# A change to a kernel

A Trainium2 kernel in raw Bass. Each change is traced through the code before it is run; then its result is given, and at the end why.

## The inputs

The reference program's inputs, by name, type and shape:

~~~text
x: float32 [6250, 256]
src: int32 [100000]
dst: int32 [100000]
edge_attr_256: float32 [100000, 256]
edge_attr_64: float32 [100000, 64]
edge_weight: float32 [100000]
L0_gnn_W: float32 [256, 256]
L0_gnn_att_src: float32 [4, 64]
L0_gnn_att_dst: float32 [4, 64]
L0_gnn_bias: float32 [256]
L0_gnn_prelu_a: float32 [1]
L1_gnn_W1: float32 [256, 256]
L1_gnn_b1: float32 [256]
L1_gnn_W2: float32 [256, 256]
L1_gnn_b2: float32 [256]
L1_gnn_gamma: float32 [256]
L1_gnn_beta: float32 [256]
L2_gnn_W: float32 [256, 256]
L2_gnn_b: float32 [256]
L3_gnn_Wq: float32 [256, 256]
L3_gnn_bq: float32 [256]
L3_gnn_Wk: float32 [256, 256]
L3_gnn_bk: float32 [256]
L3_gnn_Wv: float32 [256, 256]
L3_gnn_bv: float32 [256]
L3_gnn_We: float32 [64, 32]
L3_gnn_be: float32 [32]
L3_gnn_Wo: float32 [256, 256]
L3_gnn_bo: float32 [256]
L3_gnn_ln1_g: float32 [256]
L3_gnn_ln1_b: float32 [256]
L3_gnn_ln2_g: float32 [256]
L3_gnn_ln2_b: float32 [256]
L3_gnn_W1: float32 [256, 1024]
L3_gnn_b1: float32 [1024]
L3_gnn_W2: float32 [1024, 256]
L3_gnn_b2: float32 [256]
L3_gnn_alpha: float32 [1]
L3_gnn_beta: float32 [1]
~~~

## The kernel

This version passes the check below. Parts that the changes do not touch are left out, as marked.

~~~python
import numpy as np
from contextlib import ExitStack, contextmanager
import concourse.bass as bass
from concourse import mybir
F32 = mybir.dt.float32
I32 = mybir.dt.int32
BF16 = mybir.dt.bfloat16
ALU = mybir.AluOpType
ACT = mybir.ActivationFunctionType
AX = mybir.AxisListType
P = 128
N = 6250
E = 100000
D = 256
NODE_TILES = -(-N // P)
EDGE_TILES = -(-E // P)
NT = 50
NP = NT * P
SPARE_ROW = NODE_TILES * P
GROUP = 4
RING = 4
STEPS = -(-(EDGE_TILES + NODE_TILES - 1) // (GROUP * RING)) * GROUP * RING
# ... lines 23 to 25 left out
EA_TILES = STEPS - (NODE_TILES - 1)
# ... lines 27 to 46 left out
    def tick(self, ins):
        ins.then_inc(self.sem, 1)
        self.n += 1
        return ins
    def wait(self):
        self.eng.wait_ge(self.sem, self.base + self.n)
    def then(self, ins):
        self.tick(ins)
        self.wait()
def long_loop(eng, start, end):
    return eng.bass.Fori(start, end, engines=bass.OrderedEngineSet([eng.engine]), hint_back_edge=True)
# ... lines 58 to 69 left out
def one_ahead(eng, nc, table, top, ahead, now, depth=1):
    def one_pass(it, last):
        steps = None
        if table is not None:
            steps = load_indices(nc, eng, table, it * (RING * GROUP), RING * GROUP, top)
# ... lines 75 to 86 left out
def load_indices(nc, eng, row, at, count, top):
    _, values = nc.values_load_multi_w_load_instructions(
        row[0:1, bass.ds(at, count)], engines=[eng.engine], min_val=0, max_val=top,
        skip_runtime_bounds_check_because="step tables are built in range by prepare()")
    return values
class Shared:
    pass
def allocate(nc, ctx):
    k = Shared()
    def sb(name, shape, dt=F32):
        return ctx.enter_context(nc.sbuf_tensor(name, shape, dt))
# ... lines 98 to 102 left out
    k.src_idx = sb("src_idx", [P, STEPS], I32)
    k.src = sb("src_f", [P, STEPS])
    k.dloc = sb("dloc", [P, STEPS])
    k.keep = sb("keep", [P, STEPS])
# ... lines 107 to 110 left out
    k.step_j = sb("step_j", [1, STEPS], I32)
    k.step_i = sb("step_i", [1, STEPS], I32)
    k.psum = ctx.enter_context(nc.psum_tensor("psum", [P, 8, 512], F32))
    k.ones16 = sb("ones16", [1, P], BF16)
# ... lines 115 to 126 left out
BANKS = 2
NODE_PASSES = NT // (2 * PAIRS)
# ... lines 129 to 152 left out
def transpose_pair(pe, psum_bank, rows, ident, halves=2):
    for t in range(2):
        for h in range(halves):
            at = (t * halves + h) * P
            ins = pe.transpose(psum_bank[:, at:at + P], rows[:, t, h * P:(h + 1) * P], ident)
    return ins
def prepare(nc, k, src, dst, weight, gcn_bias, x, w, att_src, att_dst, bias):
    with ExitStack() as ctx:
        def sb(name, shape, dt=F32):
            return ctx.enter_context(nc.sbuf_tensor(name, shape, dt))
        sem = ctx.enter_context(semaphores(nc))
        raw = sb("p_raw", [P, 2, SEL_TILES, P], I32)
        spare = k.acc[:].rearrange("p t w -> p (t w)")
        tiles = spare[:, 0:SEL_TILES * 3 * P].rearrange("p (c a l) -> p c a l", c=SEL_TILES, a=3)
        spare = spare[:, SEL_TILES * 3 * P:]
        step_i32 = sb("p_step_i32", [P, STEPS], I32)
        lane_i32 = sb("p_lane_i32", [P, 1], I32)
        step = sb("p_step", [P, STEPS])
        ones = sb("p_ones", [P, P])
        bound = sb("p_bound", [P, NODE_TILES])
        below = sb("p_below", [P, SEL_TILES, NODE_TILES])
        last = sb("p_last", [NODE_TILES, 1])
        left = sb("p_left", [NODE_TILES, STEPS])
# ... lines 176 to 200 left out
        select_ready, slots_ready = sem("p_select_ready"), sem("p_slots_ready")
# ... lines 202 to 215 left out
        rest = sb("n0_rest", [P, NT, 4])
        parts = sem("n0_parts")
# ... lines 218 to 225 left out
        NOPEN = NODE_TILES - 1
# ... lines 227 to 275 left out
        def _(act):
            act.dma_start(bias_row[:], gcn_bias.partition_broadcast(P)).then_inc(bias_landed, 16)
            act.wait_ge(bias_landed, 16)
            for half in k.gcn[1].rearrange("(h t p) d -> h p t d", h=2, p=P):
                act.dma_start(half, bias_row[:].unsqueeze(1).to_broadcast([P, NT // 2, D])).then_inc(table_out, 16)
            act.wait_ge(zeroed, 1)
            for table in k.gcn[2:]:
                for half in table.rearrange("(h t p) d -> h p t d", h=2, p=P):
                    act.dma_start(half, zero[:].unsqueeze(1).to_broadcast([P, NT // 2, D])).then_inc(table_out, 16)
# ... lines 285 to 293 left out
        def _(dve):
            ch = Chain(dve, dve_done)
            ch.tick(dve.memset(ones[:], 1.0))
            ch.tick(dve.memset(k.ones16[:], 1.0))
            ch.tick(dve.memset(dlocbuf[:], 0.0))
            ch.tick(dve.memset(rowbuf[:, SEL_TILES - 1, :, :], 0.0))
            ch.tick(dve.memset(k.keep[:, 0:1], 0.0))
# ... lines 301 to 304 left out
            ch.tick(dve.tensor_scalar(bound[:], step[:, 0:NODE_TILES], float(P), float(P), ALU.mult, ALU.add))
            for c in range(SEL_TILES):
                ch.tick(dve.tensor_scalar(lanes[:, c:c + 1], k.lane[:], float(P * c), None, ALU.add))
# ... lines 308 to 316 left out
            for a, lane in enumerate((0, P - 1)):
                ch.tick(dve.tensor_scalar(lane_is[:, a:a + 1], k.lane[:], float(lane), None, ALU.is_equal))
# ... lines 319 to 322 left out
            ch.tick(dve.tensor_scalar(pick[:, 3, :], k.iota[:], float(P - 1), lane_is[:, 0:1], ALU.is_equal, ALU.mult))
            ch.tick(dve.tensor_scalar(k.anti[:], k.iota[:], k.lane[:, 0:1], float(P - 1), ALU.add, ALU.is_equal))
# ... lines 325 to 336 left out
            ch.then(dve.tensor_tensor(last[:], ps[0:NODE_TILES, 0, 0:1], k.lane[0:NODE_TILES, :], ALU.add))
            dve.tensor_scalar(left[:], step[0:NODE_TILES, :], last[:, 0:1], None, ALU.is_gt).then_inc(left_ready, 1)
# ... lines 339 to 341 left out
            ch.tick(dve.tensor_scalar(jcol[:, 0:SEL_TILES - 1], ps[:, 3, 0:SEL_TILES - 1], float(P), None, ALU.mult))
            ch.tick(dve.tensor_scalar(jcol[0:LAST_ROWS, SEL_TILES - 1:SEL_TILES],
                                        ps[0:LAST_ROWS, 3, SEL_TILES - 1:SEL_TILES], float(P), None, ALU.mult))
            ch.wait()
            ch.tick(dve.tensor_copy(k.step_j[:], jrow[0:1, :]))
            ch.tick(dve.tensor_tensor(k.keep[:, 1:STEPS], jrow[:, 1:STEPS], jrow[:, 0:STEPS - 1], ALU.is_equal))
            ch.then(dve.tensor_tensor(irow[:], step[:], jrow[:], ALU.subtract))
# ... lines 349 to 352 left out
            dve.wait_ge(slots_ready, 1)
            for h in range(2):
# ... lines 355 to 357 left out
                ch.tick(dve.scalar_tensor_tensor(out=k.dloc[:, at], in0=jrow[:, at], scalar=-float(P),
# ... lines 359 to 363 left out
            ch.then(dve.tensor_scalar(k.last_gap[:], k.dloc[:], float(P - 1), -BIG, ALU.is_gt, ALU.mult))
# ... lines 365 to 377 left out
            for c in range(SEL_TILES):
                rows = P if c < SEL_TILES - 1 else LAST_ROWS
                dve.wait_ge(rows_ready, c + 1)
                bank = ps[0:rows, 6 + c % 2, 0:2 * P]
                ch.tick(dve.tensor_copy(rowbuf[0:rows, c, :, :], bank.rearrange("p (a l) -> p a l", a=2)))
                ch.tick(dve.tensor_scalar(dlocbuf[0:rows, c, :], bank[:, P:2 * P], jcol[0:rows, c:c + 1], None,
                                          ALU.subtract))
# ... lines 385 to 388 left out
            ch.then(dve.tensor_scalar(flat(above[:]), flat(dlocbuf[:]), float(P - 1), -BIG, ALU.is_gt, ALU.mult))
# ... lines 390 to 407 left out
            for it in passes(dve, NODE_PASSES):
                for b in range(PAIRS):
# ... lines 410 to 413 left out
                    dve.tensor_copy(k.att[:, bass.ds(2 * m, 2), :], hp[:, :, D:WC]).then_inc(parts, 1)
# ... lines 415 to 417 left out
            ch = Chain(dve, parts, NT // 2)
            ch.wait()
            ch.then(dve.tensor_copy(k.att16[:, :, :, 0], k.att[:, :, 4:8]))
            ch.then(dve.tensor_tensor(rest[:], k.att[:, :, 4:8], k.att16[:, :, :, 0], ALU.subtract))
            ch.then(dve.tensor_copy(k.att16[:, :, :, 1], rest[:]))
            ch.then(dve.tensor_tensor(k.att16[:, :, :, 2], rest[:], k.att16[:, :, :, 1], ALU.subtract))
        @block.tensor
        def _(pe):
# ... lines 426 to 428 left out
            for c in range(SEL_TILES):
                ins = pe.matmul(ps[0:NODE_TILES, 0, 0:1], below[:, c, :], ones[:, 0:1],
# ... lines 431 to 448 left out
            ins.then_inc(slots_ready, 1)
# ... lines 450 to 484 left out
def gat_edges(nc, k):
    H = 4
    SB = P // H
    BLOCKS = STEPS // SB
    GB = SB // GROUP
# ... lines 490 to 494 left out
    with ExitStack() as ctx:
        def sb(name, shape, dt=F32):
            return ctx.enter_context(nc.sbuf_tensor(name, shape, dt))
        sem = ctx.enter_context(semaphores(nc))
        idx = [sb(f"e0_idx{u}", [P, SB], I32) for u in range(2)]
        rows = [sb(f"e0_rows{u}", [P, SB, W]) for u in range(2)]
        drow = [sb(f"e0_drow{q}", [P, GROUP * P], BF16) for q in range(RING)]
        spread = [sb(f"e0_spread{b}", [P, GROUP * P], BF16) for b in range(2)]
        onehot = [sb(f"e0_onehot{b}", [P, GROUP, P]) for b in range(2)]
# ... lines 504 to 512 left out
        first = [sb(f"e0_first{u}", [P, 1]) for u in range(2)]
# ... lines 514 to 531 left out
        def _(sp):
            sp.wait_ge(cleared, SETUP)
            for it in ends_apart(sp, ROUNDS):
                for u in range(2):
# ... lines 536 to 540 left out
                    for a in range(2):
                        at = n * SB if a == 0 else (STEPS - SB) - n * SB
                        for to, row, lo in ((join, a, 1), (gap, 2 + a, 0)):
                            sp.dma_start(to[u][0:1, a, :, lo:lo + SB],
                                         k.rows_link[row:row + 1, bass.ds(at, SB)].unsqueeze(1)
                                         .to_broadcast([1, H, SB])).then_inc(tables_landed[u], 16)
# ... lines 547 to 552 left out
        def _(pool):
            pool.memset(k.acc[:, NT // 2:NT, :], 0.0).then_inc(half_cleared, 1)
# ... lines 555 to 599 left out
        def _(pe):
# ... lines 601 to 611 left out
            def block_steps(n, half):
                return load_indices(nc, pe, k.step_j, n * SB + half * 16, 16, NODE_TILES - 1)
            def add_up(n, u, q):
# ... lines 615 to 617 left out
                for s in range(GROUP):
                    pe.wait_ge(added, n * NADD + q * GROUP + s + (3 if q else 1))
                    pe.matmul(k.psum[:, s, 0:W], onehot[q % 2][:, s, :], rows[u][:, q * GROUP + s, :],
# ... lines 621 to 658 left out
        def _(dve):
# ... lines 660 to 664 left out
            setup.tick(dve.memset(k.acc[:, 0:NT // 2, :], 0.0))
# ... lines 666 to 671 left out
            def spread_group(n, u, q):
# ... lines 673 to 675 left out
                if q == 0:
                    dve.tensor_scalar(first[u][:], drow[0][:, 0:1], k.lane[:, 0:1], None, ALU.is_equal)
# ... lines 678 to 681 left out
            def mark(n, q):
                wait_if_any(dve, summed, n * SB + (q - 1) * GROUP + 2 * SB)
                one_hot(dve, k, onehot[q % 2], n * GB + q).then_inc(onehot_ready, 1)
            def weigh(n, u, q):
# ... lines 686 to 690 left out
                dve.tensor_tensor(half, half, w.unsqueeze(3).to_broadcast([P, GROUP, H // 2, D // H]), ALU.mult
                                  ).then_inc(weighed, 1)
            def rescale(n, j):
                at = k.acc[:, bass.ds(j, 1), :].rearrange("p o w -> p (o w)")
                dve.wait_ge(added, n * NADD + GROUP)
                dve.tensor_tensor(at[:, 0:D].rearrange("p (h c) -> p h c", h=H),
                                  at[:, 0:D].rearrange("p (h c) -> p h c", h=H),
                                  scale[:].unsqueeze(2).to_broadcast([P, H, D // H]), ALU.mult).then_inc(added, 1)
                dve.tensor_tensor(at[:, D:D + H], at[:, D:D + H], scale[:], ALU.mult).then_inc(added, 1)
            def add_group(n, q, js):
                for s in range(GROUP):
                    st = q * GROUP + s
                    dve.wait_ge(summed, n * SB + st + 1 + 2 * SB)
                    dve.wait_ge(added, n * NADD + 2 + st + GROUP)
                    at = k.acc[:, bass.ds(js[st % 16], 1), :].rearrange("p o w -> p (o w)")
                    dve.tensor_tensor(at, at, k.psum[:, s, 0:W], ALU.add).then_inc(added, 1)
            def block_steps(n, half):
                return load_indices(nc, dve, k.step_j, n * SB + half * 16, 16, NODE_TILES - 1)
# ... lines 709 to 723 left out
            def link_steps(n, u, ch):
# ... lines 725 to 732 left out
                ch.then(dve.tensor_tensor(step_down[:], far[u][:, 0, :, 0], far[u][:, 1, ::-1, SB], ALU.subtract))
                dve.tensor_scalar(step_down[:], step_down[:], 0.0, None, ALU.min).then_inc(step_ready, 1)
            def find_top(n, u, ch):
                dve.wait_ge(back_ready, n + 1)
                steps = bass.ds(n * SB, SB)
                wide = lambda t: t[:, steps].unsqueeze(1).to_broadcast([P, H, SB])
                per_head = lambda t: t.rearrange("p (h s) -> p h s", h=H)
                ch.tick(dve.tensor_tensor(reach[:, 0], per_head(k.psum[:, BACK, P:2 * P]), wide(k.first_gap), ALU.add))
                ch.tick(dve.tensor_scalar(scale[:], k.psum[:, BACK, 3 * P:3 * P + H], -1.0, first[u][:, 0:1],
# ... lines 742 to 750 left out
            for it in ends_apart(dve, ROUNDS):
                for u in range(2):
# ... lines 753 to 756 left out
                    for q in range(GB):
# ... lines 758 to 777 left out
                        if q == 7:
                            dve.tensor_tensor(logit[:], logit[:], top[:], ALU.subtract).then_inc(arg_ready, 1)
# ... lines 780 to 798 left out
def one_hot(dve, k, out, g):
    return dve.tensor_tensor(out[:], k.iota[:].unsqueeze(1).to_broadcast([P, GROUP, P]),
                             k.dloc[:, bass.ds(g * GROUP, GROUP)].unsqueeze(2).to_broadcast([P, GROUP, P]),
# ... lines 802 to 804 left out
def over_tiles(row, width=D):
    return row.unsqueeze(1).to_broadcast([P, 2, width])
# ... lines 807 to 813 left out
        ins = dve.bn_aggr(mean_var[:, t, :], stats[:, t, :])
    ins.then_inc(var_ready, 1)
def norm_apply(dve, ch, out, value, mean_var, std):
    ch.then(dve.reciprocal(std[:], std[:]))
    for t in range(2):
        ch.tick(dve.tensor_scalar(out[:, t, :], value[:, t, :], mean_var[:, t, 0:1], std[:, t:t + 1],
                                    ALU.subtract, ALU.mult))
# ... lines 821 to 823 left out
    ch.then(dve.scalar_tensor_tensor(out=shift[:], in0=mean_var[:, :, 0], scalar=-1.0, in1=std[:],
                                     op0=ALU.mult, op1=ALU.mult))
def norm_rows(act, out, value, std, shift):
    for t in range(2):
        ins = act.activation(out[:, t, :], value[:, t, :], ACT.Identity, bias=shift[:, t:t + 1], scale=std[:, t:t + 1])
    return ins
def gat_finish(nc, k, x, slope):
    H = 4
    with ExitStack() as ctx:
        def sb(name, shape, dt=F32):
            return ctx.enter_context(nc.sbuf_tensor(name, shape, dt))
        sem = ctx.enter_context(semaphores(nc))
        own = sb("n1_own", [P, NT, H])
        top = sb("n1_top", [P, NT, H])
        scaled = sb("n1_scaled", [P, NT, H])
        den = sb("n1_den", [P, NT, H])
# ... lines 840 to 859 left out
        def per_head(table, m):
            return table[:, bass.ds(2 * m, 2), :].unsqueeze(3).to_broadcast([P, 2, H, D // H])
# ... lines 862 to 871 left out
        def _(pool):
            for m in range(NT // 2):
                pool.wait_ge(out_ready, m + 1 + CREDIT)
                pool.dma_start(pair(k.x1, m), k.acc[:, 2 * m:2 * m + 2, 0:D]).then_inc(stored, 16)
            pool.wait_ge(stored, 16 * (NT // 2))
        @block.scalar
        def _(act):
# ... lines 879 to 894 left out
            def norm(it, b):
                m = it * PAIRS + b
                act.wait_ge(scale_ready, m + 1)
                for t in range(2):
                    ins = act.activation(k.acc[:, bass.ds(2 * m + t, 1), 0:D].rearrange("p o d -> p (o d)"),
# ... lines 900 to 904 left out
        def _(dve):
# ... lines 906 to 908 left out
            ch.then(dve.memset(k.acc[:, NODE_TILES:NT, :], 0.0))
            maxima, weights = (k.acc[:, :, D + a * H:D + (a + 1) * H] for a in (1, 0))
            flag = k.acc[:, :, D + 2 * H:D + 2 * H + 1].to_broadcast([P, NT, H])
# ... lines 912 to 917 left out
            ch.then(dve.tensor_tensor(scaled[:], scaled[:], top[:], ALU.subtract))
            dve.tensor_tensor(own[:], own[:], top[:], ALU.subtract).then_inc(diff_ready, 1)
# ... lines 920 to 928 left out
            def weigh_sums(it, b):
# ... lines 930 to 932 left out
                for t in range(2):
                    a = scaled[:, bass.ds(2 * m + t, 1), :].rearrange("p o h -> p (o h)")
                    ch.tick(dve.tensor_tensor(
                        y[b][:, t].rearrange("p (h c) -> p h c", h=H),
                        k.acc[:, bass.ds(2 * m + t, 1), 0:D].rearrange("p o (h c) -> p (o h) c", h=H),
                        a.unsqueeze(2).to_broadcast([P, H, D // H]), ALU.mult))
# ... lines 939 to 950 left out
                norm_stats(dve, ch, y[b], stats[b], mean_var[b], var_ready)
                assert ch.n == 9
            def scale(it, b):
                m = it * PAIRS + b
                ch = Chain(dve, norm_chain, m * 2)
                dve.wait_ge(std_ready, m + 1)
                norm_scale(dve, ch, mean_var[b], std[b], shift[b])
                dve.sem_inc(scale_ready, 1)
                assert ch.n == 2
            staged([(1, weigh_sums), (2, scale), (1, combine)])(dve)
def gin_edges(nc, k, src_cols, edge_attr):
    ROUND = 10
    BATCH = 5
    RING_TILES = 2 * ROUND * GROUP
    GROUPS = STEPS // GROUP
    TILE_GROUPS = EA_TILES // GROUP
    STALE = -(-(NODE_TILES - 1) // GROUP)
    BATCHES = 2 * ROUND // BATCH
    with ExitStack() as ctx:
        def sb(name, shape, dt=F32):
            return ctx.enter_context(nc.sbuf_tensor(name, shape, dt))
        sem = ctx.enter_context(semaphores(nc))
        tile_src = sb("g_tile_src", [P, TILE_COLS], I32)
        idx = sb("g_idx", [P, BATCHES * BATCH * GROUP], I32)
        rows = sb("g_rows", [P, RING_TILES, D])
# ... lines 976 to 983 stand in the diff
            sem(f"g_{n}") for n in ("src_landed", "slots_ready", "slot_chain", "idx_ready", "passed", "moved", "added",
                                    "msg_ready"))
        onehot_ready, summed, stepped = (sem(f"g_{n}") for n in ("onehot_ready", "summed", "stepped"))
        block = ctx.enter_context(nc.Block())
        parts = k.psum[:].rearrange("p b (t d) -> p (b t) d", d=D)
        def walk(eng):
            for r in (0, 1):
                yield r, r
            with eng.Fori(1, 9) as t:
                with eng.Fori(0, 2) as h:
                    yield t * 2 + h, h
            for r in (18, 19, 20):
                yield r, r % 2
        class Group:
            def __init__(self, r, h, q):
                if q >= ROUND:
                    r, h, q = r + 1, h * -1 + 1, q - ROUND
                self.r, self.q, self.g = r, q, r * ROUND + q
                self.slot = h * (ROUND * GROUP) + q * GROUP
                self.has_tiles = not isinstance(r, int) or self.g < TILE_GROUPS
                self.live = not isinstance(r, int) or self.g < GROUPS
        def tiles_of(at):
            return rows[:, bass.ds(at.slot, GROUP), :].rearrange("p s d -> p (s d)")
        @block.sync
        def _(sp):
            sp.dma_start(tile_src[:], src_cols).then_inc(src_landed, 16)
            def load(r, q):
                g = r * ROUND + q
                wait_if_any(sp, moved, g - BATCH + 1)
# ... lines 1013 to 1035 left out
        def _(act):
# ... lines 1037 to 1039 left out
            def move_group(at):
                act.wait_ge(attr_landed[at.q % BATCH], (at.r * 2 + at.q // BATCH + 1) * 16)
                act.wait_ge(added, at.g + 1)
                act.copy(flat(k.psum[:, 4 + 2 * (at.q % 2):6 + 2 * (at.q % 2), :]), flat(attr[at.q % BATCH][:])
                         ).then_inc(moved, 1)
            def relu_group(at):
                act.wait_ge(added, at.g + 1 + 2)
                act.activation(tiles_of(at), tiles_of(at), ACT.Relu).then_inc(msg_ready, 1)
            def next_index(r, h, u):
                for q in range(u * BATCH, (u + 1) * BATCH):
                    act.wait_ge(gathered[q], (r + 1) * (16 * GROUP))
                act.copy(idx[:, bass.ds(h * (ROUND * GROUP) + u * (BATCH * GROUP), BATCH * GROUP)],
                         tile_src[:, bass.ds((r + 2) * (ROUND * GROUP) + u * (BATCH * GROUP), BATCH * GROUP)]
                         ).then_inc(idx_ready, 1)
            move_group(Group(0, 0, 0))
            move_group(Group(0, 0, 1))
            relu_group(Group(0, 0, 0))
            for r, h in walk(act):
                for q in range(ROUND):
                    if not Group(r, h, q).live:
                        continue
                    if Group(r, h, q + 2).has_tiles:
                        move_group(Group(r, h, q + 2))
                    if Group(r, h, q + 1).has_tiles:
                        relu_group(Group(r, h, q + 1))
                    if q % BATCH == BATCH - 1 and (not isinstance(r, int)
                                                   or ((r + 2) * ROUND + q) * GROUP < EA_TILES):
                        next_index(r, h, q // BATCH)
# ... lines 1068 to 1074 stand in the diff
            for n in range(2, -(-EA_TILES // RING_TILES)):
                ch.then(dve.scalar_tensor_tensor(out=turns[:], in0=k.step_i[:], scalar=float(n * RING_TILES),
# ... lines 1077 to 1089 stand in the diff
            def add_group(at):
                dve.wait_ge(gathered[at.q], (at.r + 1) * (16 * GROUP))
                dve.wait_ge(moved, at.g + 1)
                dve.tensor_tensor(tiles_of(at), flat(k.psum[:, 4 + 2 * (at.q % 2):6 + 2 * (at.q % 2), :]),
# ... lines 1094 to 1103 stand in the diff
                for q in range(ROUND):
                    if not Group(r, h, q).live:
                        continue
                    if Group(r, h, q + 1).live:
                        mark(Group(r, h, q + 1))
# ... lines 1109 to 1116 stand in the diff
            pe.wait_ge(slots_ready, 2)
            for r, h in walk(pe):
                for q in range(ROUND):
                    at = Group(r, h, q)
                    if not at.live:
# ... lines 1122 to 1141 stand in the diff
        for t in range(2):
            at = (h * 2 + t) * P
            ins = pe.transpose(bank[:, at:at + P], rows[:, t, h * P:(h + 1) * P], ident)
    return ins
def gin_nodes(nc, k, w1, b1, w2, b2, gamma, beta, w_next):
    with ExitStack() as ctx:
        def sb(name, shape, dt=F32):
            return ctx.enter_context(nc.sbuf_tensor(name, shape, dt))
        sem = ctx.enter_context(semaphores(nc))
        B = range(PAIRS)
        ws = [sb(f"n2_w{n}", [P, 2, D]) for n in range(3)]
        b1_col, rows3 = sb("n2_b1", [P, 2]), sb("n2_rows", [P, 3, D])
        eps = sb("n2_eps", [P, 1])
        xin = [sb(f"n2_x{b}", [P, 2, D]) for b in B]
        y = [sb(f"n2_y{b}", [P, 2, D]) for b in B]
        out = [sb(f"n2_out{b}", [P, 2, D]) for b in B]
        turned_sb = [sb(f"n2_turned{b}", [P, 2, 2 * P]) for b in B]
        hidden = [sb(f"n2_hidden{b}", [P, 2, 2 * P]) for b in B]
        stats = [sb(f"n2_stats{b}", [P, 2, 6]) for b in B]
        mean_var = [sb(f"n2_mv{b}", [P, 2, 2]) for b in B]
        std = [sb(f"n2_std{b}", [P, 2]) for b in B]
        shift = [sb(f"n2_shift{b}", [P, 2]) for b in B]
        consts = sem("n2_consts")
        landed = [sem(f"n2_landed{b}") for b in B]
        stored = [sem(f"n2_stored{b}") for b in B]
# ... lines 1167 to 1240 left out
        def _(pe):
# ... lines 1242 to 1248 left out
            def turn_z(it, b):
                m = it * PAIRS + b
                pe.wait_ge(z_copied, m + 1)
                turn_pair(pe, k.psum[:, Z_BANK], k.acc[:, 2 * m:2 * m + 2, 0:D], k.ident[:]).then_inc(z_turned, 1)
# ... lines 1253 to 1316 left out
def gcn_edges(nc, k, edge_feat, we):
# ... lines 1318 to 1320 left out
    with ExitStack() as ctx:
        def sb(name, shape, dt=F32):
            return ctx.enter_context(nc.sbuf_tensor(name, shape, dt))
# ... lines 1324 to 1326 left out
        onehot = [spare[:, b * GROUP * P:(b + 1) * GROUP * P].rearrange("p (s l) -> p s l", s=GROUP) for b in range(2)]
# ... lines 1328 to 1342 left out
        before = [sb(f"c_before{b}", [P, GROUP]) for b in range(2)]
        shift = [sb(f"c_shift{q}", [P, GROUP]) for q in range(RING)]
        update = sb("c_update", [P, SLOTS_KEPT, D])
        target = sb("c_target", [P, SLOTS_KEPT], I32)
        slot_at = sb("c_slot_at", [1, STEPS], I32)
        limit = sb("c_limit", [P, 2])
        until = sb("c_until", [P, 2])
        done_at = sb("c_done_at", [1, 2 * P], I32)
# ... lines 1351 to 1368 left out
        def _(sp):
            sp.dma_start(we_sb[:], we).then_inc(we_landed, 16)
            def load_feat(g, q):
                wait_if_any(sp, rows_done, g - RING + 1)
                i = load_indices(nc, sp, k.step_i, g * GROUP, GROUP, EA_TILES - 1)
# ... lines 1374 to 1395 left out
        def _(dve):
# ... lines 1397 to 1402 left out
            ch.tick(dve.tensor_scalar(away, k.src[:], -1.0, float(SPARE_ROW), ALU.mult, ALU.add))
# ... lines 1404 to 1406 left out
            def build(it, q):
# ... lines 1408 to 1411 left out
                one_hot(dve, k, onehot[b], g)
                dve.wait_ge(srow_landed[q], (it + 1) * 16)
                for s in range(GROUP):
                    st = g * GROUP + s
                    dve.tensor_scalar(same[b][:, s, :], srow[q][:, s, :], k.src[:, bass.ds(st, 1)],
                                      k.weight[:, bass.ds(st, 1)], ALU.is_equal, ALU.mult)
                    ch.tick(dve.scalar_tensor_tensor(
                        out=dump[b][:, s, :], in0=srow[q][:, s, :], scalar=k.src[:, bass.ds(st, 1)],
# ... lines 1420 to 1426 left out
            def make_tables():
                ch = Chain(dve, tables)
                ch.tick(dve.memset(one[:], 1.0))
                ch.tick(dve.tensor_scalar(slot_at[:], k.step_i[:], SLOTS_KEPT - 1, None, ALU.bitwise_and))
# ... lines 1431 to 1433 left out
                for n in range(2):
                    ch.tick(dve.tensor_scalar(limit[:, n:n + 1], k.lane[:], float(GROUP),
                                              float(GROUP - 1 + n * GROUP * P), ALU.mult, ALU.add))
                ch.wait()
                for n in range(2):
                    ch.then(dve.scalar_tensor_tensor(out=again, in0=irow, scalar=limit[:, n:n + 1],
                                                     in1=one[:].to_broadcast([P, STEPS]), op0=ALU.is_le, op1=ALU.mult,
# ... lines 1441 to 1447 left out
            def accumulate(it, q, slots):
# ... lines 1449 to 1452 left out
                for s in range(GROUP):
                    st = g * GROUP + s
                    slot = slots[q * GROUP + s]
                    dve.wait_ge(accumulated, st * 2 + 2)
                    dve.tensor_tensor(target[:, bass.ds(slot, 1)], shift[q][:, s:s + 1], k.src[:, bass.ds(st, 1)],
                                      ALU.add).then_inc(accumulated, 1)
                    to = update[:, bass.ds(slot, 1), :].rearrange("p o d -> p (o d)")
                    dve.scalar_tensor_tensor(
                        out=to, in0=to, scalar=again[:, bass.ds(st, 1)],
                        in1=k.psum[:, 2 + 2 * (q % 2) + s // 2, (s % 2) * D:(s % 2 + 1) * D],
                        op0=ALU.mult, op1=ALU.add).then_inc(accumulated, 1)
            def one_pass(it, last):
                slots = load_indices(nc, dve, slot_at, it * (RING * GROUP), RING * GROUP, SLOTS_KEPT - 1)
# ... lines 1466 to 1480 left out
        def _(pe):
# ... lines 1482 to 1490 left out
            def mix_group(it, q):
# ... lines 1492 to 1495 left out
                for s in range(GROUP):
                    ins = pe.matmul(k.psum[:, b, s * P:(s + 1) * P], onehot[b][:, s, :], same[b][:, s, :],
# ... lines 1498 to 1523 left out
            one_ahead(pe, nc, k.step_j, NODE_TILES - 1, mix_group, spread_group)
# ... lines 1525 to 1569 left out
def gcn_nodes(nc, k, gamma, beta, wq, wk, wv, bqkv):
    with ExitStack() as ctx:
        def sb(name, shape, dt=F32):
            return ctx.enter_context(nc.sbuf_tensor(name, shape, dt))
# ... lines 1574 to 1604 left out
        QKV_BANK = 2
# ... lines 1606 to 1659 left out
        def _(pe):
# ... lines 1661 to 1678 left out
            def project(it, b):
# ... lines 1680 to 1682 left out
                for t in range(2):
                    for n in range(3):
                        bank, at = (0, t * D) if n == 0 else (1 + t, (n - 1) * D)
                        bank += QKV_BANK + 3 * (b % BANKS)
                        for h in range(2):
                            ins = pe.matmul(k.psum[:, bank, at:at + D], turned_sb[b % 3][:, h, t * P:(t + 1) * P],
# ... lines 1689 to 1692 left out
        def _(dve):
# ... lines 1694 to 1738 left out
            def keep_rows(it, b):
                m = it * PAIRS + b
                bank = QKV_BANK + 3 * (b % BANKS)
                dve.wait_ge(projected, m + 1)
                dve.wait_ge(b_rows_ready, 1)
                dve.tensor_tensor(k.q[:, bass.ds(2 * m, 2), :], k.psum[:, bank, :].rearrange("p (t d) -> p t d", t=2),
                                  over_tiles(b_rows[:, 0, :]), ALU.add)
                dve.tensor_tensor(kv[b][:], k.psum[:, bank + 1:bank + 3, :],
# ... lines 1747 to 1749 left out
def att_edges(nc, k):
# ... lines 1751 to 1753 left out
    BLOCKS = STEPS // SB
    GB = SB // GROUP
    GROUPS = BLOCKS * GB
    BUFS = 3
# ... lines 1758 to 1768 left out
    with ExitStack() as ctx:
        def sb(name, shape, dt=F32):
            return ctx.enter_context(nc.sbuf_tensor(name, shape, dt))
        sem = ctx.enter_context(semaphores(nc))
        idx = [sb(f"s3_idx{u}", [P, SB], I32) for u in range(BUFS)]
        rows = [sb(f"s3_rows{u}", [P, SB, SLOT]) for u in range(BUFS)]
# ... lines 1775 to 1778 left out
        onehot = [sb(f"s3_onehot{b}", [P, GROUP, P]) for b in range(2)]
# ... lines 1780 to 1782 left out
        first = [sb(f"s3_first{u}", [P, 1]) for u in range(BUFS)]
# ... lines 1784 to 1824 left out
        class Group:
            def __init__(self, n, q, by=0):
                q += by
                self.q = q % GB
                shift = q // GB
                if isinstance(n, int):
                    n += shift
                    self.n, self.u, self.turn = n, n % BUFS, n // BUFS
                    self.live = 0 <= n < BLOCKS
                else:
                    c = n.c + 2 + shift
                    self.n, self.u, self.turn = n.it * BUFS + c, c % BUFS, n.it + c // BUFS
                    self.live = True
                self.g = self.n * GB + self.q
                self.slot = self.u * GB + self.q
                self.b = (self.u * GB + self.q) % 2
                self.steps = slice(self.q * GROUP, (self.q + 1) * GROUP)
# ... lines 1842 to 1844 left out
        def _(sp):
# ... lines 1846 to 1854 left out
            def load_tables(at):
                wait_if_any(sp, back_ready, at.n)
                sp.dma_start(stop[:], k.rows_stop[bass.ds(at.n * SB, SB), :].unsqueeze(0)
                             .to_broadcast([H, SB, P + 1])).then_inc(tables_landed, 16)
                for a in range(2):
                    begin = at.n * SB if a == 0 else (STEPS - SB) - at.n * SB
                    for to, row, lo in ((join, a, 1), (gap, 2 + a, 0)):
                        sp.dma_start(to[a:a + 1, :, lo:lo + SB],
                                     k.rows_link[row:row + 1, bass.ds(begin, SB)].unsqueeze(1)
                                     .to_broadcast([1, H, SB])).then_inc(tables_landed, 16)
# ... lines 1865 to 1876 left out
        def _(pool):
            def gather(at):
# ... lines 1879 to 1882 left out
                for s in range(GROUP):
                    st = at.q * GROUP + s
                    pool.indirect_dma_start(rows[at.u][:, st, 0:2 * D], None, k.kv,
                                            bass.IndirectOffsetOnAxis(ap=idx[at.u][:, st:st + 1], axis=0)
                                            ).then_inc(gathered[at.slot], 16)
            def weigh(at):
# ... lines 1889 to 1891 left out
                pool.tensor_tensor(mine, mine, w.unsqueeze(3).to_broadcast([P, GROUP, ON_POOL, DH]), ALU.mult
# ... lines 1893 to 1902 left out
        def _(act):
# ... lines 1904 to 1906 left out
            def spread_group(at):
# ... lines 1908 to 1912 left out
                if at.q == 0:
                    act.activation(first[at.u][:], off[:, 0:1], ACT.Relu, bias=one[:, 0:1], scale=-1.0)
# ... lines 1915 to 1927 left out
            def mark(at):
                wait_if_any(act, summed, (at.g - 1) * GROUP)
                act.wait_ge(apart_ready, at.g + 1)
                act.activation(flat(onehot[at.b][:]), flat(apart[:]), ACT.Relu, bias=one[:, 0:1], scale=-1.0
# ... lines 1932 to 1976 left out
        def _(pe):
            pe.wait_ge(cleared, SETUP)
            def look_up(at):
                j = load_indices(nc, pe, k.step_j, at.g * GROUP, GROUP, NODE_TILES - 1)
# ... lines 1981 to 1987 left out
            def add_up(at):
# ... lines 1989 to 1992 left out
                for s in range(GROUP):
# ... lines 1994 to 1997 left out
                    pe.matmul(k.psum[:, s, 0:W], onehot[at.b][:, s, :], rows[at.u][:, at.q * GROUP + s, D:SLOT],
# ... lines 1999 to 2007 left out
            def hand_back(at):
                pe.wait_ge(far_ready, at.n + 1)
                steps = bass.ds(at.n * SB, SB)
                wide = lambda t: t[:, steps].unsqueeze(1).to_broadcast([P, H, SB])
# ... lines 2012 to 2035 left out
        def _(dve):
            ch = Chain(dve, cleared)
            ch.tick(dve.memset(k.acc[:, 0:1, 0:D], 0.0))
# ... lines 2039 to 2045 left out
            ch.tick(dve.tensor_scalar(anti[:], k.iota[:], k.lane[:, 0:1], float(P - 1), ALU.add, ALU.is_equal))
            ch.tick(dve.tensor_copy(ident16[:], k.ident[:]))
            for a in range(4):
                ch.tick(dve.tensor_scalar(is_row[:, a:a + 1], k.lane[0:4, :], float(a), None, ALU.is_equal))
# ... lines 2050 to 2058 left out
            def add_features(at):
                dve.wait_ge(gathered[at.slot], (at.turn + 1) * (16 * GROUP))
                to = keys(at).rearrange("p s (h c) -> p s h c", h=H)
                ep = k.psum[:, EP, 0:GROUP * DH].rearrange("p (s c) -> p s c", s=GROUP)
                dve.tensor_tensor(to, to, ep.unsqueeze(2).to_broadcast([P, GROUP, H, DH]), ALU.add).then_inc(ep_added, 1)
# ... lines 2064 to 2072 left out
            def finish_logits(at):
                dve.wait_ge(reduced, at.g + 1)
                w = k.weight[:, bass.ds(at.n * SB, SB)].unsqueeze(1).to_broadcast([P, H, SB])
                dve.scalar_tensor_tensor(out=logit[at.u][:], in0=logit[at.u][:], scalar=float(DH) ** -0.5, in1=w,
# ... lines 2077 to 2097 left out
            def find_top(at):
# ... lines 2099 to 2102 left out
                dve.tensor_scalar(step_down[:], link[:, 0:H], 0.0, first[at.u][:, 0:1], ALU.min, ALU.mult)
            def below_top(at):
                dve.wait_ge(topped, at.n + 1)
                dve.tensor_tensor(logit[at.u][:], logit[at.u][:], top[:], ALU.subtract).then_inc(arg_ready, 1)
            def weigh(at):
# ... lines 2108 to 2110 left out
                dve.tensor_tensor(mine, mine, w.unsqueeze(3).to_broadcast([P, GROUP, OWN, DH]), ALU.mult
                                  ).then_inc(dve_weighed, 1)
            def sums_of(j):
                return k.acc[:, bass.ds(j, 1), :].rearrange("p o w -> p (o w)")
            def rescale(at, j):
                to = sums_of(j)
                dve.wait_ge(weight_ready, 2 * at.n + 2)
                wait_if_any(dve, added, at.n * NADD)
                dve.tensor_tensor(to[:, 0:D].rearrange("p (h c) -> p h c", h=H),
                                  to[:, 0:D].rearrange("p (h c) -> p h c", h=H),
                                  scale.unsqueeze(2).to_broadcast([P, H, DH]), ALU.mult).then_inc(added, 1)
                dve.tensor_tensor(to[:, D:W], to[:, D:W], scale, ALU.mult).then_inc(added, 1)
            def add_step(at, s, j):
                if not at.live:
                    return
                st = at.q * GROUP + s
                dve.wait_ge(summed, at.g * GROUP + s + 1)
                dve.wait_ge(added, at.n * NADD + 2 + st)
                to = sums_of(j[s])
                dve.scalar_tensor_tensor(out=to, in0=to, scalar=k.keep[:, bass.ds(at.g * GROUP + s, 1)],
                                         in1=k.psum[:, s, 0:W], op0=ALU.mult, op1=ALU.add).then_inc(added, 1)
            for n in periods(dve):
                for q in range(GB):
                    at, done, sums = Group(n, q), block_before(n, 1), Group(n, q, -ADD)
                    j = None
                    if sums.live:
                        j = load_indices(nc, dve, k.step_j, sums.g * GROUP, GROUP, NODE_TILES - 1)
# ... lines 2138 to 2168 left out
def att_nodes(nc, k, wo, w1, w2, b1, rows, mixes, out_dram):
# ... lines 2170 to 2172 left out
    with ExitStack() as ctx:
        def sb(name, shape, dt=F32):
            return ctx.enter_context(nc.sbuf_tensor(name, shape, dt))
# ... lines 2176 to 2180 left out
        share = sb("n4_share", [P, NT, H])
# ... lines 2182 to 2221 left out
        def _(pool):
            pool.wait_ge(share_ready, 1)
            def average(it, b):
                m = it * PAIRS + b
                pool.wait_ge(avg_turned, m + 1)
                for t in range(2):
                    w = share[:, bass.ds(2 * m + t, 1), :].rearrange("p o h -> p (o h)")
                    ins = pool.tensor_tensor(
                        avg[b % 3][:, t].rearrange("p (h c) -> p h c", h=H),
                        k.acc[:, bass.ds(2 * m + t, 1), 0:D].rearrange("p o (h c) -> p (o h) c", h=H),
                        w.unsqueeze(2).to_broadcast([P, H, D // H]), ALU.mult)
# ... lines 2233 to 2316 left out
        def _(dve):
# ... lines 2318 to 2322 left out
            ch.then(dve.memset(k.acc[:, NODE_TILES:NT, :], 0.0))
            ch.then(dve.tensor_scalar(share[:], k.acc[:, :, D:D + H], 1e-30, None, ALU.max))
# ... lines 2325 to 2370 left out
def build(nc, a, out):
    with ExitStack() as ctx:
# ... lines 2373 to 2375 left out
        with scope("acc", [P, NT, D + 9]) as k.acc:
            with scope("is_last", [P, STEPS]) as k.is_last, scope("anti", [P, P]) as k.anti:
                with scope("att", [P, NT, 8]) as k.att:
                    with scope("att16", [P, NT, 4, 3], BF16) as k.att16:
# ... lines 2380 to 2383 left out
            k.spare = k.acc[:].rearrange("p t w -> p (t w)")
            k.acc = k.acc[:, :, 0:D]
            gin_edges(nc, k, a["src_cols"], a["edge_attr"])
            with scope("support", [P, NT, D]) as k.support:
                gin_nodes(nc, k, a["l1_w1"], a["l1_b1"], a["l1_w2"], a["l1_b2"], a["l1_gamma"], a["l1_beta"], a["l2_w"])
                gcn_edges(nc, k, a["edge_feat"], a["l3_we"])
        with scope("queries_sums", [P, NT + 1, D + 8]) as k.shared:
            k.q, k.acc = k.shared[:, 1:NT + 1, 0:D], k.shared[:, 0:NT, :]
# ... lines 2392 to 2435 left out
~~~

## The check

Each version is built for the chip and then run in the instruction-level simulator with its race detector on. The run must end, and the outputs must be finite and agree with the reference within bounds. A version can fail by a data race, a semaphore race, a deadlock, NaN or inf, wrong values, a read of memory that it has not written, or a refusal by the build. The simulator fills memory that was never written with NaN and refuses most reads of bytes that still belong to an earlier tile.

## Change 1, to the kernel above

~~~diff
--- before.py
+++ after.py
@@ -976,8 +976,9 @@
         attr = [sb(f"g_attr{a}", [P, GROUP, D]) for a in range(BATCH)]
         onehot = [sb(f"g_onehot{b}", [P, GROUP, P]) for b in range(2)]
         turns = sb("g_turns", [1, STEPS])
-        slot_at, part_at, base_at = (sb(f"g_{n}", [1, STEPS], I32) for n in ("slot_at", "part_at", "base_at"))
-        zero16 = sb("g_zero16", [1, 2 * D], BF16)
+        slot_at = sb("g_slot_at", [1, STEPS], I32)
+        first_at, next_at = (sb(f"g_{n}", [1, STEPS // 2], I32) for n in ("first_at", "next_at"))
+        moves = sb("g_moves", [P, STEPS // 2])
         gathered = [sem(f"g_gathered{q}") for q in range(ROUND)]
         attr_landed = [sem(f"g_attr_landed{a}") for a in range(BATCH)]
         src_landed, slots_ready, slot_chain, idx_ready, passed, moved, added, msg_ready = (
@@ -1068,7 +1069,7 @@
         @block.vector
         def _(dve):
             dve.sem_inc(added, 2)
-            dve.sem_inc(stepped, 2)
+            dve.sem_inc(stepped, 2 * GROUP)
             dve.sem_inc(onehot_ready, 2)
             ch = Chain(dve, slot_chain)
             ch.then(dve.tensor_scalar(turns[:], k.step_i[:], float(RING_TILES), None, ALU.is_ge))
@@ -1077,13 +1078,10 @@
                                                  in1=turns[:], op0=ALU.is_ge, op1=ALU.add))
             dve.scalar_tensor_tensor(out=slot_at[:], in0=turns[:], scalar=-float(RING_TILES), in1=k.step_i[:],
                                      op0=ALU.mult, op1=ALU.add).then_inc(slots_ready, 1)
-            by_group = lambda t: t[:].rearrange("o (g s) -> o g s", s=GROUP)
-            ch.tick(dve.memset(zero16[:], 0.0))
-            ch.then(dve.tensor_scalar(by_group(base_at), by_group(k.step_j)[:, :, 0:1].to_broadcast([1, GROUPS, GROUP]),
-                                      float(NT - GROUP), None, ALU.min))
-            ch.then(dve.tensor_tensor(part_at[:], k.step_j[:], base_at[:], ALU.subtract))
-            odd = part_at[:].rearrange("o (g b s) -> o g b s", b=2, s=GROUP)[:, :, 1, :]
-            dve.tensor_scalar(odd, odd, float(GROUP), None, ALU.add).then_inc(slots_ready, 1)
+            by_pair = lambda t: t[:].rearrange("p (n s) -> p n s", s=2)
+            ch.tick(dve.tensor_scalar(moves[:], by_pair(k.keep)[:, :, 1], -1.0, 1.0, ALU.mult, ALU.add))
+            ch.then(dve.tensor_copy(first_at[:], by_pair(k.step_j)[:, :, 0]))
+            dve.tensor_tensor(next_at[:], by_pair(k.step_j)[:, :, 1], first_at[:], ALU.subtract).then_inc(slots_ready, 1)
             def mark(at):
                 dve.wait_ge(summed, at.g + 1)
                 one_hot(dve, k, onehot[at.q % 2], at.g).then_inc(onehot_ready, 1)
@@ -1094,10 +1092,14 @@
                                   tiles_of(at), ALU.add).then_inc(added, 1)
             def sum_group(at, j):
                 dve.wait_ge(summed, at.g + 1 + 2)
-                dve.wait_ge(stepped, at.g + 2)
-                to = k.acc[:, bass.ds(j, GROUP), :]
-                dve.tensor_tensor(to, to, parts[:, at.q % 2 * GROUP:at.q % 2 * GROUP + GROUP, :], ALU.add
-                                  ).then_inc(stepped, 1)
+                for n in range(2):
+                    first, following = (k.acc[:, bass.ds(j[n] + d, 1), :].rearrange("p o d -> p (o d)") for d in range(2))
+                    bank = 2 * (at.q % 2) + n
+                    dve.wait_ge(stepped, at.g * GROUP + 2 * n + 2 * GROUP)
+                    dve.tensor_tensor(first, first, k.psum[:, bank, 0:D], ALU.add).then_inc(stepped, 1)
+                    dve.scalar_tensor_tensor(out=following, in0=k.psum[:, bank, D:2 * D],
+                                             scalar=moves[:, bass.ds(at.g * 2 + n, 1)], in1=following,
+                                             op0=ALU.mult, op1=ALU.add).then_inc(stepped, 1)
             mark(Group(0, 0, 0))
             add_group(Group(0, 0, 0))
             for r, h in walk(dve):
@@ -1109,8 +1111,8 @@
                     if Group(r, h, q + 1).has_tiles:
                         add_group(Group(r, h, q + 1))
                     if q % 2 == 0:
-                        j = load_indices(nc, dve, base_at, Group(r, h, q).g * GROUP, GROUP + 1, NT - GROUP)
-                    sum_group(Group(r, h, q), j[q % 2 * GROUP])
+                        j = load_indices(nc, dve, first_at, Group(r, h, q).g * 2, 4, NODE_TILES - 1)
+                    sum_group(Group(r, h, q), j[q % 2 * 2:q % 2 * 2 + 2])
         @block.tensor
         def _(pe):
             pe.sem_inc(summed, 2)
@@ -1122,20 +1124,21 @@
                         continue
                     if q % 2 == 0:
                         m = load_indices(nc, pe, slot_at, at.g * GROUP, 2 * GROUP, RING_TILES - 1)
-                        to = load_indices(nc, pe, part_at, at.g * GROUP, 2 * GROUP, 2 * GROUP - 1)
-                    pe.wait_ge(stepped, at.g + 1)
-                    banks = [k.psum[:, 2 * (q % 2) + n, :] for n in range(2)]
-                    for bank in banks:
-                        pe.matmul(bank, k.ones16[:], zero16[:], start=True, stop=False)
+                        moved = load_indices(nc, pe, next_at, at.g * 2, 4, 1)
+                    pe.wait_ge(stepped, (at.g + 1) * GROUP)
                     if at.has_tiles:
                         pe.wait_ge(msg_ready, at.g + 1 + RING)
                     pe.wait_ge(onehot_ready, at.g + 1 + 2)
-                    for s in range(GROUP):
-                        st = q % 2 * GROUP + s
-                        pe.matmul(parts[:, bass.ds(to[st], 1), :].rearrange("p o d -> p (o d)"), onehot[q % 2][:, s, :],
-                                  rows[:, bass.ds(m[st], 1), :].rearrange("p o d -> p (o d)"), start=False, stop=False)
-                    for bank in banks:
-                        ins = pe.matmul(bank[:, 0:8], k.ones16[:], zero16[:, 0:8], start=False, stop=True)
+                    for n in range(2):
+                        bank = 2 * (q % 2) + n
+                        st = q % 2 * GROUP + 2 * n
+                        halves = parts[:, 2 * bank:2 * bank + 2, :]
+                        pe.matmul(halves[:, 0, :], onehot[q % 2][:, 2 * n, :],
+                                  rows[:, bass.ds(m[st], 1), :].rearrange("p o d -> p (o d)"), start=True, stop=False)
+                        ins = pe.matmul(halves[:, bass.ds(moved[st // 2], 1), :].rearrange("p o d -> p (o d)"),
+                                        onehot[q % 2][:, 2 * n + 1, :],
+                                        rows[:, bass.ds(m[st + 1], 1), :].rearrange("p o d -> p (o d)"),
+                                        start=False, stop=True)
                     ins.then_inc(summed, 1)
 def turn_pair(pe, bank, rows, ident):
     for h in range(2):
~~~

### Trace

1. Hunks in order.
 - Buffers: `part_at`, `base_at`, `zero16` go. `first_at`, `next_at` ([1, STEPS // 2], I32) and `moves` ([P, STEPS // 2], F32) come.
 - `stepped` starts at 2 * GROUP instead of 2.
 - The tables become pair tables built from `k.step_j` and `k.keep`.
 - `sum_group`: one add over four node tiles becomes two adds per bank, with four increments of `stepped`.
 - DVE index load: 4 values of `first_at`, top NODE_TILES - 1.
 - PE: the zeroing and closing matmuls on banks 0 to 3 go. Each bank takes two matmuls, the second at half `moved`.

2. Constants. NODE_TILES = 49 and EDGE_TILES = 782, so 830 rounds up to 832 = STEPS. GROUPS = 208 and STEPS // 2 = 416. Per partition, 2 * 3328 + 1024 = 7680 bytes leave and 2 * 1664 + 1664 = 4992 arrive. Space shrinks.

3. Table build. `moves` is 1 - keep at odd steps; `keep` is 1 where step s has the same j as step s - 1 (`jrow[:, 1:STEPS], jrow[:, 0:STEPS - 1], ALU.is_equal`). Its producers ran in `prepare`. `next_at` is j(2p+1) - j(2p). With i = step - j, and a total of edge tiles plus node tiles, each step advances one of the two, so the difference is 0 or 1, matching the top of 1. Thus `moves` and `next_at` agree.

4. Are the tables complete before use? `ch.tick(... moves ...)` and then `ch.then(... first_at ...)` wait for both. `next_at` reads `first_at` after that wait and raises `slots_ready` to 2; `pe.wait_ge(slots_ready, 2)` holds the PE. DVE loads only `first_at` and `moves`, both already waited for. This is needed, since the Trainium skill's VectorE page says DRAIN does not make a same-engine read after a write safe.

5. Index loads. At g = 0 the load covers entries 0 to 3: pairs 0, 1 for g = 0 and 2, 3 for g = 1. At q = 1, `j[2:4]` is taken. At r = 20, q = 6, g = 206 reads 412 to 415, the last of 416. ROUND = 10 is even, so g and q have the same parity. On the PE, q = 1, n = 1 gives st = 6 and `moved[3]`; `m[6]`, `m[7]` are the right steps. The local name `moved` hides the semaphore, but the PE body, which is printed whole, never waits on that semaphore.

6. Bounds: j up to 48, plus 1 gives 49, inside NT = 50. The old four-tile window already reached tile 49.

7. `stepped` on DVE. Start 8. Group 0: n = 0 waits 8, two increments give 10; n = 1 waits 10, ends at 12. Group 1 waits 12. Group 207 waits 836 = 8 + 4 * 207. Every wait needs all earlier sums, so updates of one acc tile never overlap. Within a pair, `first` and `following` are tiles j and j + 1, disjoint, so no wait between them is needed.

8. `stepped` on PE. Group 0 waits 4, group 1 waits 8, both met by the start value. Group 2 waits 12, which means group 0 is summed. In general 4(g + 1) equals 8 + 4(g - 1), all sums through g - 2. Could group g - 1's increments fill in? Its first op waits for 4g + 4 itself, so no. No other engine increments after the start.

9. Bank conflict? Group g uses banks 2 * (q % 2) and the next one. PE refills them only after step 8's wait; DVE reads after `summed` reaches g + 3, raised by the last matmul of group g. The TensorE page states MATMULs complete in program order, so that one increment covers both banks. `mark` waits g + 1 on `summed`, so the one-hot of group g - 2 is already consumed. No cycle appears: PE for g needs sums of g - 2, and DVE sums g after PE.

10. PSUM accumulation. The first matmul has start=True: the bank's bits clear and columns 0:256 are overwritten. With moved = 0 the second finds bits set and adds. With moved = 1 it lands in 256:512, where bits are clear, and overwrites. The PSUM page gives exactly that rule over the whole 2 KiB bank. In the moved case the closing flag falls on the other half of the same bank; the old code likewise closed with only `bank[:, 0:8]`, and the page says `last_mm` has no observable effect.

11. Suspicion: with moved = 0, columns 256:512 are not written in this group, yet DVE reads `k.psum[:, bank, D:2 * D]`. The factor is `moves` = 0, so finite leftovers vanish, but NaN times 0 stays NaN. Early groups likely have moved = 0, because 782 tiles over 49 node tiles is about 16 per node tile. So the leftovers come from earlier phases. Clearing bits does not change data (same page), so old values stay readable.

12. Who wrote those columns? `k.psum` is one tensor for the whole kernel. `gat_edges` writes `k.psum[:, s, 0:W]` in banks 0 to 3; that covers the accumulated width, not 512. `transpose_pair` fills all 512 columns of a bank, and the selection matmuls write others, but the bank numbers and any clearing of PSUM are in lines left out. The printed lines neither show a hole nor close it. It stays a possible NaN, not an established one.

13. Operand rules. `scalar_tensor_tensor` has one PSUM input, one SBUF input, an SBUF output and an fp32 [P, 1] scalar. The plain add has one PSUM input as well. Matmul output is 256 fp32 columns at offset 0 or 1024 bytes, within one bank. The removed zeroing carried no wait; the `stepped`, `msg_ready` and `onehot_ready` waits still precede the first matmul.

14. Weighing. Pair arithmetic, semaphore counts, bounds, and bank reuse all close. The riskiest new access is the masked read of the second half of a bank; `scalar=moves[...]` removes any finite leftover, but the writer before the first group is unseen. If it fails, NaN reaching `k.acc` is the likely form. The forecast is a pass with reduced confidence.

Verdict before the run: it passes the check (chance of passing: 62 in 100).

### Result

The version read memory that it had not written, or went out of bounds.

~~~text
RuntimeError: Attempt to read data for psum tensor psum (id: 1) accessed memory that's partially uninitialized
~~~

## Trying a fix

Steps 11 and 12 found this fault: `psum` is refused as partially uninitialized because with `moved` 0 no matmul fills columns 256:512, which `sum_group` reads as `D:2 * D`. A repair must write banks 0 to 3 once, before `slots_ready` reaches 2.

~~~diff
--- before.py
+++ after.py
@@ -1080,4 +1080,5 @@
                                      op0=ALU.mult, op1=ALU.add).then_inc(slots_ready, 1)
             by_pair = lambda t: t[:].rearrange("p (n s) -> p n s", s=2)
+            ch.tick(dve.memset(k.psum[:, 0:4, :], 0.0))
             ch.tick(dve.tensor_scalar(moves[:], by_pair(k.keep)[:, :, 1], -1.0, 1.0, ALU.mult, ALU.add))
             ch.then(dve.tensor_copy(first_at[:], by_pair(k.step_j)[:, :, 0]))
~~~

The memset makes every masked half a written, finite value, and `ch.then` waits for it before `slots_ready` lets the PE start. Banks 4 to 7, which the Activation engine fills meanwhile, are untouched, and no SBUF is added. The remaining risk is that the refusal comes from the bits cleared by `start=True` in each group, which one early memset would not cure. That is less likely than a half never written. Chance of passing: 79 in 100.

The patched version passed the check.

The run confirms that one write of banks 0 to 3 suffices in the simulator; the patched version was not run on a chip. It cures the fault and keeps the pair tables and both matmuls per bank; it adds only a one-time memset ahead of the pair tables. "A repair must write banks 0 to 3 once" is too strict: no column outside 256:512 of each bank needs the write, once before the first read or again in each group, since the first matmul of every pair writes columns 0:256. That earlier phases left a part unwritten rests on left-out lines.

## Why change 1 failed

The check refuses a read of PSUM that was never written; `moves` = 0 masks the value, not the read.

Before the change, `pe.matmul(bank, k.ones16[:], zero16[:], start=True, stop=False)` wrote the whole bank in every group. The PSUM page says data persists across kernels and a fresh process reads 0.0, so a chip would be harmed only if a leftover were NaN or inf; that is not run.

The trace in hindsight. Steps 11 and 12 found the right read and left it open, yet step 14 forecast a pass. Step 13's "The removed zeroing carried no wait" is true but too narrow: it asked only about waits. The diff's removed lines also held the one printed writer that covered each bank whole in every group. The printed `gat_edges` matmul into these banks reaches only `k.psum[:, s, 0:W]`, as step 12 itself noted.

Step 14 also named the wrong form, "NaN reaching `k.acc` is the likely form". The stated check refuses a read of unwritten memory at the read, before the zero factor acts. The counts in steps 2, 5, 7 and 8 recount correctly.

To carry over. When a change drops a write that covered a whole buffer, such as a PSUM bank, and the code still reads a part that the remaining instructions write only for some indices, find the write that covers that part before its first read; a zero factor does not excuse the read.
